# A change to a kernel

A Trainium2 kernel in raw Bass. Each change is traced through the code before it is run; then its result is given, and at the end why.

## The inputs

From the reference program:

~~~python
kernel_name = 'mk_xattn_ffn_d1_seqx_r4_fa3e8d'
~~~

The reference program's inputs, by name, type and shape:

~~~text
x: float32 [8, 256, 512]
fside_S2_0: float32 [256]
ctx_2048: float32 [8, 256, 512]
L0_xattn_k: float32 [32, 512]
L0_ffn_gate_w: float32 [8, 512]
L0_ffn_shared_wg: float32 [704, 512]
L0_ffn_shared_wu: float32 [704, 512]
L0_ffn_shared_wd: float32 [512, 704]
L0_ffn_exp_wg: float32 [8, 352, 512]
L0_ffn_exp_wu: float32 [8, 352, 512]
L0_ffn_exp_wd: float32 [8, 512, 352]
~~~

## The kernel

This version passes the check below. Parts that the changes do not touch are left out, as marked.

~~~python
from contextlib import ExitStack
import concourse.bass as bass
from concourse import mybir
ALU = mybir.AluOpType
ACT = mybir.ActivationFunctionType
AX_X = mybir.AxisListType.X
F32 = mybir.dt.float32
F16 = mybir.dt.float16
I32 = mybir.dt.int32
U32 = mybir.dt.uint32
P = 128
B, S, L = 8, 256, 512
NH = 8
H = S // NH
LB = L // P
HG = 8
G = H // HG
RG = HG * NH
TG = B * RG
Q = TG // P
T = B * S
COLS = B * NH * NH
E = 8
FF = 352
FK = -(-FF // P)
SFF = 704
SM = -(-SFF // P)
HALF = SFF % P
SH_GU = LB * 2 * SFF
SH_W = SH_GU + SM * L
SH_PIECE = 1024
SH_PIECES = -(-SH_W // SH_PIECE)
EX_W = 2 * LB * FF + FK * L
EX_PARTS = 4
EX_PIECE = EX_W // EX_PARTS
TILES = 2 * T // P + E - 1
TURNED_LAST = 2
EROWS = T + P
TROWS = E * EROWS + P
ROW_W = 2 * L + 16
SLOT = slice(L, L + 2)
RING = 4
FRONT = 2 * RING
EPS = 1e-5
ROUTE_SCALE = 2.5
WS = 256.0
SLOTS = -(-TILES // RING) * RING
CONST_W = 4 * P + 20 + SLOTS + Q + 1
KREV = L + P
SPLITS = 3
DVE_LOWS = (0, 1, 3, 5, 6, 7, 8, 9, 11) + tuple(range(2 * HG - 2, H, 2))
DOWN_AT = SM
WARM = 20
def xattn_moe(nc, x, ctx, ctx_hidden, skip, krev, gate_w, shared_w, expert_w, consts, table0, zeros, out):
    split_filters = nc.dram_tensor("split_filters", [H, 2 * KREV], F16).ap()
# ... lines 56 to 60 left out
    pair_words = nc.dram_tensor("pair_rows", [TROWS, ROW_W // 2], I32).ap()
    pair_rows = pair_words.bitcast(F16)
    with ExitStack() as stack:
        def sb(name, shape, dt):
            return stack.enter_context(nc.sbuf_tensor(name, shape, dt))
        def sem(name):
            return stack.enter_context(nc.semaphore(name))
        ps = stack.enter_context(nc.psum_tensor("banks", [P, 8, 512], F32))
        arena = sb("arena", [P, E * EX_W], F32)
        place = [0]
        def carve(words):
            place[0] += words
            return arena[:, place[0] - words:place[0]]
# ... lines 74 to 91 left out
        experts = arena[:, :].bitcast(F16)
        x_tok = [sb(f"x_tok{i}", [P, Q, L], F32) for i in range(2)] + [x_tok2]
        normed_rows = sb("normed", [P, Q * ROW_W // 2], F32)
        normed = normed_rows[:, 0:Q * L].rearrange("p (q l) -> p q l", q=Q)
# ... lines 96 to 104 left out
        stage = [stages[:, 0:EX_PIECE], stages[:, EX_PIECE:2 * EX_PIECE],
                 x_tok[1].rearrange("p q l -> p (q l)")[:, 0:EX_PIECE], mixT[:, 0:EX_PIECE]]
        early = {1: 3 * EX_W, 2: 4 * EX_W, 4: 5 * EX_W}
        pool_expert = 2
        pool_parts = (0, 1)
        def raw_piece(e, c):
            if e in early:
                return arena[:, early[e] + c * EX_PIECE:early[e] + (c + 1) * EX_PIECE]
            return stage[c]
        def high_done(e, c):
            return SH_PIECES + e * EX_PARTS + c + 1
        def low_count(e):
            return EX_PARTS * (e + 1) - (len(pool_parts) if e >= pool_expert else 0)
# ... lines 118 to 122 left out
        ident, block8, before, ones = (con[:, i * P:(i + 1) * P] for i in range(4))
# ... lines 124 to 183 left out
        by_token, by_hidden = ([t[:, EX_PIECE + i * FK * P:EX_PIECE + (i + 1) * FK * P].bitcast(F16) for i in range(2)]
                               for t in (x_tok[1].rearrange("p q l -> p (q l)"), mixT))
        whole = (FK - 1) * P
        hm_tail = slice(FK * P - FF + whole, FK * P)
# ... lines 188 to 228 left out
        mix_done = sem("mix_done")
        v_ready = sem("v_ready")
        skip_ready = sem("skip_ready")
        tokT_ready = sem("tokT_ready")
        tokT_done = sem("tokT_done")
# ... lines 234 to 277 left out
        bank = [ps[:, i, :] for i in range(8)]
        GATE, UP = bank[4], bank[5]
# ... lines 280 to 305 left out
        def turn_bank(name, g, k):
            n = sum(len(list(turns_of(*w))) for w in turn_order[:turn_order.index((name, g))])
            return bank[6 + (n + k) % 2]
        first_bank = bank[4:4 + Q]
        turned_bank = bank[5]
        def tile_bank(slot, half):
            return bank[2 * (slot % 2) + half][:, 0:FF]
        def out_bank(t):
            return bank[4 + (2 + t % 2 if isinstance(t, int) and t >= TILES - TURNED_LAST else 0)]
        def first_rows(half, b2):
            q = slice(2 * half, 2 * half + 2)
            return (x_tok[0][b2 * RG:(b2 + 1) * RG, q, :],
                    x_rows[0].rearrange("(q t) r l -> t r q l", t=2)[b2][:, q, :])
        def backward(raw, parts):
            return bass.AP(raw.tensor, raw.offset + L - 1, [raw.ap[0], [L, parts], [-1, L]])
        def toeplitz(s, part, d):
            return filt[s % 2][:, part * L + d * P:part * L + (d + 1) * P]
        def low_done(s, n=LB - 1):
            on_dve = sum(1 for i in DVE_LOWS if i <= s)
            if s in DVE_LOWS:
                return kvl_by_dve, on_dve + Q - 1
            return kvl_by_pool, LB * (s - on_dve) + n + 1
        def by_tile(v, q):
            c = COLS // Q
            return v.rearrange("p (a t) -> p a t", t=COLS)[:, :, q * c:(q + 1) * c]
        def heads(v):
            return v.rearrange("p (a r) -> p a r", r=RG)
        def gate_up_part(t, at, m):
            dims = [[2 * SFF, LB], [SFF - HALF, 1 if half_tile(m) else 2], [1, P]]
            return bass.AP(t.tensor, t.offset + at + m * P, [t.ap[0]] + dims)
        def shared_width(i):
            return LB * P if i == 0 else SH_PIECE
        def shared_loads(i):
            return 3 if i == DOWN_AT else 2 if 0 < i < DOWN_AT else 1
        def shared_raw(i):
            return shared_stage[i][:, 0:shared_width(i)]
        def as_piece(raw, i):
            return raw if i >= DOWN_AT else raw.rearrange("p (a h c) -> p a h c", a=LB, c=P)
        def shared_piece(i, down, gate_up):
            if i >= DOWN_AT:
                return down[:, (i - DOWN_AT) * SH_PIECE:(i - DOWN_AT + 1) * SH_PIECE]
            return gate_up_part(gate_up, 0, i)
        def down_bank(g, q):
            return bank[q] if g == G - 2 else bank[4 + (q if g == G - 1 else q % 2)]
        def half_tile(m):
            return isinstance(m, int) and m == 0
# ... lines 352 to 356 left out
        def _(sp):
            def load_filter(s):
                sp.wait_ge(filt_ready, s)
                sp.dma_start(filt_raw.rearrange("p (t l) -> p t l", t=2), filters[s]).then_inc(filt_in, 16)
            def load_rows(dst, src, done):
                for b2 in range(2):
                    sp.dma_start(dst[b2 * RG:(b2 + 1) * RG, :, :],
                                 src.rearrange("(q t) r l -> t r q l", t=2)[b2]).then_inc(done, 16)
            def load_context(g):
                sp.wait_ge(skip_done, Q * g)
                load_rows(ctx_tok, ctx_rows[g], ctx_in[g])
            def load_hidden(g):
                sp.dma_start(cT[g % 2], ctx_hidden[g]).then_inc(cT_in[g], 16)
            def store(dst, src, done):
                for b2 in range(2):
                    sp.dma_start(dst.rearrange("(q t) r l -> t r q l", t=2)[b2],
                                 src[b2 * RG:(b2 + 1) * RG, :, :]).then_inc(done, 16)
# ... lines 374 to 389 left out
            def load_piece(e, c):
                done = early_in[e][c] if e in early else stage_in[c]
                sp.dma_start(raw_piece(e, c), expert_w[bass.ds(e, 1), :, c * EX_PIECE:(c + 1) * EX_PIECE]
                             .rearrange("e p n -> (e p) n")).then_inc(done, 16)
            def load_expert(e, *parts):
                for c in parts or range(EX_PARTS):
                    if e not in early:
                        sp.wait_ge(piece_l, low_count(0 if e == 3 else 3 if e == 5 else e - 1) - EX_PARTS + c + 1)
                    load_piece(e, c)
            def turn_rows(g):
                if g > 0:
                    sp.wait_ge(gu_ready, SM * g)
                for q in range(Q):
                    sp.wait_ge(xf_low, Q * g + q + 1)
                    sp.dma_start(xf[:, :, :, q * P:(q + 1) * P].rearrange("p t a c -> p (t a) c"),
                                 kept[g][:, q, 0:2 * L], transpose=True).then_inc(xf_in, 16)
# ... lines 406 to 417 left out
            load_filter(1)
            load_rows(x_tok[1], x_rows[1], x_in[1])
            sp.dma_start(pair_words[E * EROWS:TROWS, SLOT], table0[0:P, :]).then_inc(init_done, 16)
            sp.dma_start(pair_rows[E * EROWS:TROWS, 0:2 * L], zeros.bitcast(F16)).then_inc(init_done, 16)
# ... lines 422 to 442 left out
            for g in range(1, G):
# ... lines 444 to 452 left out
                if g >= 2:
                    sp.wait_ge(base_ready, Q * (g - 1))
                    store(out_rows[g - 2], x_tok[(g - 2) % 3], base_stored)
                if 1 < g < G - 1:
                    load_context(g + 1)
                load_filter(s0 + 4)
                if g == 1:
                    sp.wait_ge(shared_l, 7)
                    load_rows(x_tok[2], x_rows[2], x_in[2])
                elif g == 2:
                    sp.wait_ge(base_stored, 32)
                    load_rows(x_tok[0], x_rows[3], x_in[3])
                for h in range(5, HG + 2):
                    if s0 + h < H:
# ... lines 467 to 480 left out
            sp.wait_ge(base_ready, Q * (G - 1))
            store(out_rows[G - 2], x_tok[(G - 2) % 3], base_stored)
            load_expert(3)
            sp.wait_ge(base_stored, 32 * (G - 1))
# ... lines 485 to 493 left out
            def row_of(t):
                return sp.value_load(tile_row[0:1, bass.ds(t, 1)], min_val=0, max_val=TROWS - P)
            def load_tile(t, slot):
                sp.dma_start(xg[slot], pair_rows[bass.ds(row_of(t), P), 0:2 * L], transpose=True
                             ).then_inc(rows_in[slot], 16)
            def load_ids(t, slot):
                sp.dma_start(ids[slot][:], pair_words[bass.ds(row_of(t), P), SLOT]).then_inc(ids_in[slot], 16)
# ... lines 501 to 510 left out
            def turn_hidden(t, slot):
                if not isinstance(t, int) or t >= 2:
                    sp.wait_ge(r_down, t - 1)
                    if not isinstance(t, int):
                        sp.sem_inc(sp_passed, 1)
                sp.wait_ge(r_hl, t + 1)
                if not isinstance(t, int):
                    sp.sem_inc(sp_passed, 1)
                sp.dma_start(by_hidden[slot].rearrange("p (a t) -> p a t", t=P), by_token[slot], transpose=True
                             ).then_inc(hidden_in[slot], 16)
            for t in range(FRONT):
# ... lines 522 to 524 left out
                if t == 1:
                    load_expert(6, 3)
                    sp.wait_ge(base_ready, Q * G)
                    store(out_rows[G - 1], x_tok[(G - 1) % 3], base_stored)
                elif t >= RING:
                    sp.wait_ge(added[t % 2], 16 * (t // 2 - 1))
# ... lines 531 to 573 left out
            def second_outer(q):
                pool.wait_ge(tokT_done, q + 1)
                pairs_of = B // Q
                to = by_tile(kv[1], q).rearrange("p a (b j i) -> p a b j i", i=NH, j=NH)
                shape = [P, LB, NH, NH]
                for b in range(pairs_of):
                    a = slice(pairs_of * q + b, None, B)
                    v, c = (heads(t)[:, a, NH:2 * NH] for t in (vT[0], cT[0]))
                    last = nc.gpsimd.tensor_tensor(to[:, :, b], v[:, :, None, :].to_broadcast(shape),
                                                   c[:, :, :, None].to_broadcast(shape), ALU.mult)
                last.then_inc(kv_ready, 1)
            def first_inverse_root(half):
                q = slice(2 * half, 2 * half + 2)
                pool.wait_ge(first_var, half + 1)
                nc.gpsimd.tensor_tensor(rstd[:, q], var_eps[:, q], minus_half[:, q], ALU.pow).then_inc(first_rstd, 1)
            def low_parts(s):
                if s not in DVE_LOWS:
                    pool.wait_ge(kvh_ready, s + Q)
                    for lb in range(LB):
                        c = slice(lb * COLS, (lb + 1) * COLS)
                        nc.gpsimd.tensor_tensor(kvl[s % SPLITS][:, c], kv[s % 2][:, c], kvh[s % SPLITS][:, c],
                                                ALU.subtract).then_inc(kvl_by_pool, 1)
            def inverse_root(n):
                pool.wait_ge(var_ready, n)
                nc.gpsimd.tensor_tensor(rstd[:], var_eps[:], minus_half[:], ALU.pow).then_inc(rstd_ready, 1)
            def place(q, k):
                return bass.IndirectOffsetOnAxis(ap=row[:, q, k:k + 1], axis=0)
# ... lines 601 to 613 left out
            def piece(i):
                pool.wait_ge(piece_h, i + 1)
                nc.gpsimd.tensor_tensor(shared_piece(i, d_l, gu_l), as_piece(shared_raw(i), i),
                                        shared_piece(i, d_h, gu_h), ALU.subtract).then_inc(shared_l, 1)
            def expert_low(e, c):
                pool.wait_ge(piece_h, high_done(e, c))
                at, raw = e * (2 * EX_W) + c * EX_PIECE, raw_piece(e, c)
                for i in range(2):
                    w = slice(i * EX_PIECE // 2, (i + 1) * EX_PIECE // 2)
                    last = nc.gpsimd.tensor_tensor(experts[:, at + EX_W:at + EX_W + EX_PIECE][:, w], raw[:, w],
                                                   experts[:, at:at + EX_PIECE][:, w], ALU.subtract)
                last.then_inc(piece_l_pool, 1)
# ... lines 626 to 677 left out
            def before_of(t):
                return pool.value_load(tile_prev[0:1, bass.ds(t, 1)], min_val=16, max_val=16 * TILES)
# ... lines 680 to 692 left out
        def _(pe):
            turn = [0]
            def take():
                k = turn[0]
                turn[0] += 1
                if k >= 2:
                    pe.wait_ge(*turn_read[k - 2])
                return bank[6 + k % 2]
            def split_products(dst, w, x, n, first=0, end=None):
                for k in range(first, end or n):
                    (wh, wl), (xh, xl) = w(k), x(k)
                    nc.tensor.matmul(dst, wh, xh, start=(k == 0), stop=False)
                    nc.tensor.matmul(dst, wh, xl, start=False, stop=False)
                    last = nc.tensor.matmul(dst, wl, xh, start=False, stop=(k == n - 1))
                return last
# ... lines 708 to 720 left out
            def transpose_tile(dst, src, done):
                for lb in range(LB):
                    last = nc.tensor.transpose(dst[:, lb * P:(lb + 1) * P], src(lb), ident)
                last.then_inc(done, 1)
            def prepare(g, tiles=range(Q)):
                for q in tiles:
                    t = take()
                    pe.wait_ge(v_ready, Q * g + q + 1)
                    transpose_tile(t, lambda lb: normed[:, q, lb * P:(lb + 1) * P], tokT_ready)
            def skip_sum(g, q):
                t = take()
                pe.wait_ge(skip_ready, Q * g + q + 1)
                nc.tensor.matmul(t, block8, skipped[q % 2][:], start=True, stop=True).then_inc(skipsum_ready, 1)
            def mix_out(g, tiles=range(Q)):
                pe.wait_ge(mix_done, HG * (g + 1))
                for q in tiles:
                    transpose_tile(take(), lambda lb: mixT[:, lb * TG + q * P:lb * TG + (q + 1) * P], outT_ready)
            def logits(g):
                turn[0] += Q
                t = take()
                pe.wait_ge(xf_in, 16 * Q * (g + 1))
                pe.wait_ge(gate_split_l, 1)
                for q in range(Q):
                    last = split_products(
                        t[:, q * E:(q + 1) * E],
                        lambda lb: (xfh[:, lb, q * P:(q + 1) * P], xfl[:, lb, q * P:(q + 1) * P]),
                        lambda lb: (gate_h[:, lb * E:(lb + 1) * E], gate_l[:, lb * E:(lb + 1) * E]), LB)
                last.then_inc(logit_ready, 1)
            def ranks(g):
                t = take()
                pe.wait_ge(picked_ready, g + 1)
                nc.tensor.matmul(t[:, 0:(Q + 1) * E], before16, picked[:].rearrange("p q e -> p (q e)"), start=True, stop=False)
                for k in range(Q):
                    last = nc.tensor.matmul(t[:, (k + 1) * E:(Q + 1) * E].rearrange("p (q e) -> p q e", e=E), ones16,
                                            picked[:, k:k + 1, :].to_broadcast([P, Q - k, E]), start=False,
                                            stop=(k == Q - 1))
                last.then_inc(rank_ready, 1)
# ... lines 758 to 766 left out
                    def weights(lb):
                        c = bass.ds(lb * 2 * SFF + half * (SFF - HALF) + m * P, P)
                        return gu_h[:, c], gu_l[:, c]
# ... lines 770 to 772 left out
            def down_products(g, q, first=0, end=SM):
                dst, c = down_bank(g, q), slice(q * P, (q + 1) * P)
                for k in range(first, end):
                    w = slice(k * L, (k + 1) * L)
                    nc.tensor.matmul(dst, hTh[:, k, c], d_h[:, w], start=(k == 0), stop=False)
                    if half_tile(k):
                        last = nc.tensor.matmul(dst, hTh[0:HALF, k, c], d_l[0:HALF, w], start=False, stop=False)
                    else:
                        nc.tensor.matmul(dst, hTl[:, k, c], d_h[:, w], start=False, stop=False)
                        last = nc.tensor.matmul(dst, hTh[:, k, c], d_l[:, w], start=False, stop=(k == SM - 1))
                return last
# ... lines 784 to 811 left out
            for q in range(Q):
                pe.wait_ge(v_ready, q + 1)
                transpose_tile(first_bank[q], lambda lb: normed[:, q, lb * P:(lb + 1) * P], tokT_ready)
            first_convolve()
# ... lines 816 to 884 left out
            def weights_of(t):
                return pe.value_load(tile_w[0:1, bass.ds(t, 1)], min_val=0, max_val=(E - 1) * 2 * EX_W)
            def need_of(t):
                return pe.value_load(tile_need[0:1, t:t + 1], min_val=low_count(pool_expert), max_val=low_count(E - 1))
# ... lines 889 to 911 left out
            def tile_hidden(t):
                pe.wait_ge(r_hl, t)
                pe.wait_ge(r_hm, t + 1)
                for k in range(FK):
                    last = nc.tensor.transpose(turned_bank[:, k * P:(k + 1) * P], hm[:, k * P:(k + 1) * P], ident)
                last.then_inc(r_hT, 1)
# ... lines 918 to 960 left out
        def _(act):
            def turn_filter(s):
                act.wait_ge(filt_in, 16 * s)
                if s >= 2:
                    act.wait_ge(conv_ready, LB * (s - 1))
                nc.scalar.activation(filt[s % 2].rearrange("p (t l) -> p t l", t=2), backward(filt_raw, 2), ACT.Copy
                                     ).then_inc(filt_ready, 1)
            def high_parts(s):
                act.wait_ge(kv_ready, LB * s)
                if s >= SPLITS:
                    act.wait_ge(conv_ready, LB * (s - SPLITS + 1))
                nc.scalar.activation(kvh[s % SPLITS], kv[s % 2], ACT.Copy).then_inc(kvh_ready, 1)
            def first_filter_high():
                act.wait_ge(first_filt_in, 16)
                nc.scalar.activation(filt[0][:, 0:L].rearrange("p (t l) -> p t l", t=1),
                                     backward(filt_raw.bitcast(F32), 1), ACT.Copy, scale=WS).then_inc(first_filt_high, 1)
            def first_turned(q):
                act.wait_ge(tokT_ready, q + 1)
                nc.scalar.copy(vT[0].rearrange("p (a t) -> p a t", a=LB)[:, :, q * P:(q + 1) * P],
                               first_bank[q].rearrange("p (a t) -> p a t", a=LB)).then_inc(tokT_done, 1)
            def first_high_parts(q):
                act.wait_ge(first_kv, q + 1)
                nc.scalar.activation(by_tile(kvh[0], q), by_tile(kv[0], q), ACT.Copy).then_inc(kvh_ready, 1)
            def next_parts(s):
                if s < H:
                    turn_filter(s)
                if s + 1 < H:
                    high_parts(s + 1)
            def layer_norm(src, done, tiles=range(Q)):
                for q in tiles:
                    nc.scalar.activation(normed[:, q, :], src[:, q, :], ACT.Identity, bias=shift[:, q:q + 1],
                                         scale=rstd[:, q:q + 1]).then_inc(done, 1)
            def values(g):
                act.wait_ge(v_shift_ready, g)
                act.wait_ge(skip_ready, Q * g)
                layer_norm(x_tok[g % 3], v_ready)
            def turned(g, tiles=range(Q)):
                if g >= 2:
                    act.wait_ge(mix_done, HG * (g - 1))
                for q in tiles:
                    act.wait_ge(tokT_ready, Q * g + q + 1)
                    nc.scalar.copy(vT[g % 2].rearrange("p (a t) -> p a t", a=LB)[:, :, q * P:(q + 1) * P],
                                   turn_bank("prep", g, q).rearrange("p (a t) -> p a t", a=LB)
                                   ).then_inc(tokT_done, 1)
            def feed_norm(g):
                act.wait_ge(shift_ready, g + 1)
                if g == 0:
                    act.wait_ge(shared_l, 6)
                elif g < G - 1:
                    act.wait_ge(rows_sent, 16 * 2 * Q * g)
                for q in range(Q):
                    if q >= 2:
                        act.wait_ge(xf_low, Q * g + q - 1)
                    x, by = x_tok[g % 3][:, q, :], dict(bias=shift[:, q:q + 1], scale=rstd[:, q:q + 1])
                    nc.scalar.activation(turn_bank("feed", g, q), x, ACT.Identity, **by).then_inc(xf_ready, 1)
                    nc.scalar.activation(kept[g][:, q, 0:L], x, ACT.Identity, **by).then_inc(xf_high, 1)
            def load_sigmoid(g):
                nc.scalar.activation(unused[:, 2 * g:2 * g + 1], ident[:, 0:1], ACT.Sigmoid)
            def load_silu(g):
                nc.scalar.activation(unused[:, 2 * g + 1:2 * g + 2], ident[:, 0:1], ACT.Silu)
            def scores(g):
                act.wait_ge(logit_ready, g + 1)
                nc.scalar.activation(score[:], turn_bank("xf", g, 0)[:, 0:Q * E].rearrange("p (q e) -> p q e", e=E),
                                     ACT.Sigmoid, scale=1 / WS).then_inc(score_ready, 1)
            def gated(g, m, gate=GATE):
                gated_silu(g, m, gate)
                gated_high(g, m)
            def gated_silu(g, m, gate=GATE):
                act.wait_ge(gu_ready, SM * g + m + 1)
                p = slice(0, HALF if half_tile(m) else P)
                if g == 0 and m in (1, 2):
                    act.wait_ge(skipsum_ready, Q + 2 * m)
                nc.scalar.activation(silu[p, :], gate[p, :], ACT.Silu, scale=1 / WS).then_inc(silu_ready, 1)
            def gated_high(g, m):
                p = slice(0, HALF if half_tile(m) else P)
                act.wait_ge(hm_done, SM * g + m + 2)
                if g > 0:
                    act.wait_ge(down_ready, Q * g)
                elif m == 2:
                    act.wait_ge(shared_l, SH_PIECES)
                nc.scalar.copy(hTh[p, bass.ds(m, 1), :].rearrange("p o t -> p (o t)"), hm[p, :]).then_inc(hh_ready, 1)
            def expert(e, *parts):
                for c in parts or range(EX_PARTS):
                    high = experts[:, e * (2 * EX_W) + c * EX_PIECE:e * (2 * EX_W) + (c + 1) * EX_PIECE]
                    if e == 3 and c == 0:
                        act.wait_ge(piece_l, low_count(1))
                    elif e == 4 and c == 0:
                        act.wait_ge(piece_l_pool, len(pool_parts))
                        act.wait_ge(piece_l, low_count(pool_expert))
                    elif e == 5 and c == 0:
                        act.wait_ge(piece_l, low_count(4))
                    if e in early:
                        act.wait_ge(early_in[e][c], 16)
                    else:
                        act.wait_ge(stage_in[c], 16 * (1 + [0, 3, 5, 6, 7].index(e)))
                    nc.scalar.activation(high, raw_piece(e, c), ACT.Copy, scale=WS).then_inc(piece_h, 1)
            def expert_for_pool(e, c):
                act.wait_ge(early_in[e][c], 16)
                raw = raw_piece(e, c)
                at = e * (2 * EX_W) + c * EX_PIECE
                nc.scalar.activation(experts[:, at:at + EX_PIECE], raw, ACT.Copy, scale=WS)
                nc.scalar.activation(raw, raw, ACT.Copy, scale=WS).then_inc(piece_h, 1)
            def shared(i):
                act.wait_ge(shared_in[i], 16 * shared_loads(i))
                raw = shared_raw(i)
                nc.scalar.activation(shared_piece(i, d_h, gu_h), as_piece(raw, i), ACT.Copy, scale=WS)
                nc.scalar.activation(raw, raw, ACT.Copy, scale=WS).then_inc(piece_h, 1)
            for half in range(2):
                act.dma_start(*first_rows(half, 1)).then_inc(first_x_in[half], 16)
            act.dma_start(filt_raw.bitcast(F32), first_filter).then_inc(first_filt_in, 16)
            act.dma_start(con[:, 4 * P:CONST_W], consts[:, 4 * P:CONST_W]).then_inc(small_const_in, 16)
            act.wait_ge(filt_all_in, 16)
            nc.scalar.activation(filt_split[:, 0:KREV], filt_all, ACT.Copy, scale=WS).then_inc(filt_split_h, 1)
            nc.scalar.activation(filt_all, filt_all, ACT.Copy, scale=WS).then_inc(filt_split_h, 1)
            act.wait_ge(first_shift, 1)
            layer_norm(x_tok[0], v_ready, range(0, 2))
            act.wait_ge(first_shift, 2)
            layer_norm(x_tok[0], v_ready, range(2, Q))
            first_filter_high()
            for q in range(Q):
                first_high_parts(q)
                first_turned(q)
            high_parts(1)
            next_parts(1)
            act.wait_ge(small_in, 32)
            nc.scalar.activation(gate_h[:], gate_raw[:], ACT.Copy, scale=WS).then_inc(gate_split_h, 1)
            shared_at = {(0, 3): [0], (0, 4): [1], (0, 5): [2], (0, 6): [3], (0, 7): [4], (0, 8): [5], (1, 1): [6]}
            for g in range(G):
                s0 = g * HG
                for h in range(1, HG + 1):
                    if g == G - 1 and h == HG - 1:
                        break
                    if g == 1 and h == 2:
                        turn_filter(s0 + h + 1)
                        shared(7)
                        high_parts(s0 + h + 2)
                        shared(8)
                        load_sigmoid(0)
                        continue
                    for i in shared_at.get((g, h), ()):
                        shared(i)
                    if g == 0 and 5 <= h <= 6:
                        turned(1, range(2 * h - 10, 2 * h - 8))
                    elif g == 1 and h == 3:
                        scores(0)
                        load_silu(0)
                        gated(0, 0)
                        next_parts(s0 + h + 1)
                        continue
                    elif g == 1 and h in (4, HG):
                        turn_filter(s0 + h + 1)
                        gated(0, h - 3)
                        high_parts(s0 + h + 2)
                        continue
                    elif g == 1 and h == 5:
                        next_parts(s0 + h + 1)
                        values(2)
                        gated(0, 2)
                        turned(2, range(0, 2))
                        continue
                    elif g == 1 and h == 6:
                        turn_filter(s0 + h + 1)
                        turned(2, range(2, Q))
                        gated(0, 3)
                        high_parts(s0 + h + 2)
                        continue
                    elif g == 2 and h == 5:
                        turn_filter(s0 + h + 1)
                        gated_silu(1, 2)
                        high_parts(s0 + h + 2)
                        gated_high(1, 2)
                        turned(3, range(0, 2))
                        continue
                    elif g == 2 and h == 6:
                        turned(3, range(2, Q))
                        gated_silu(1, 3)
                        turn_filter(s0 + h + 1)
                        gated_high(1, 3)
                        high_parts(s0 + h + 2)
                        continue
                    if g > 0 and h == 3:
                        turn_filter(s0 + h + 1)
                        scores(g - 1)
                        load_silu(g - 1)
                        high_parts(s0 + h + 2)
                        gated(g - 1, 0)
                        continue
                    next_parts(s0 + h + 1)
                    if g == 0:
                        if h == 3:
                            values(1)
                    elif h == 1:
                        feed_norm(g - 1)
                    elif h == 2:
                        load_sigmoid(g - 1)
                    elif h > 3:
                        gated(g - 1, h - 3)
                        if 1 < g < G - 1 and h == 4:
                            values(g + 1)
            act.wait_ge(mix_done, H)
            expert(0, 0)
            gated_silu(G - 2, SM - 2)
            expert(0, 1)
            gated_high(G - 2, SM - 2)
            expert(0, 2)
            gated(G - 2, SM - 1)
            feed_norm(G - 1)
            expert(0, 3)
            expert(1)
            load_sigmoid(G - 1)
            expert_for_pool(pool_expert, 0)
            expert_for_pool(pool_expert, 1)
# ... lines 1173 to 1187 left out
            def tile_silu(t, slot):
                act.wait_ge(r_gate, t + 1)
                nc.scalar.activation(silu[:, 0:FF], tile_bank(slot, 0), ACT.Silu, scale=1 / WS).then_inc(r_silu, 1)
            def tile_out(t, slot, n):
                act.wait_ge(ids_in[slot], 16 * n)
                act.wait_ge(r_down, t + 1)
                if n > 1 if isinstance(n, int) else True:
                    act.wait_ge(added[slot % 2], 16 * ((RING // 2) * (n - 2) + slot // 2 + 1))
                nc.scalar.activation(yg[slot], out_bank(t), ACT.Copy, scale=ids[slot][:, 1:2].bitcast(F32)
                                     ).then_inc(r_y, 1)
            def tile_high(t, slot, n):
                act.wait_ge(r_hm, t + 1)
                if not isinstance(n, int) or n > 0:
                    act.wait_ge(hidden_in[slot], 16 * n)
                nc.scalar.copy(by_token[slot][:, 0:FK * P], hm[:, 0:FK * P]).then_inc(r_hh, 1)
            def tile_turned_high(t, slot):
                act.wait_ge(r_hT, t - (TILES - TURNED_LAST) + 1)
                nc.scalar.copy(by_hidden[slot][:, 0:FK * P], turned_bank[:, 0:FK * P]).then_inc(r_hh, 1)
# ... lines 1206 to 1228 left out
        def _(dve):
            steps = [0]
            def link(*ins):
                for i in ins:
                    i.then_inc(dve_step, 1)
                    steps[0] += 1
                dve.wait_ge(dve_step, steps[0])
            def filter_low():
                dve.wait_ge(filt_split_h, 2)
                nc.vector.tensor_tensor(filt_split[:, KREV:2 * KREV], filt_all, filt_split[:, 0:KREV], ALU.subtract
                                        ).then_inc(filt_split_l, 1)
            def first_moments(half):
                tiles, q2 = range(2 * half, 2 * half + 2), slice(2 * half, 2 * half + 2)
                dve.wait_ge(first_x_in[half], 32)
                link(*[nc.vector.bn_stats(stats[:, q, :], x_tok[0][:, q, :]) for q in tiles])
                link(*[nc.vector.bn_aggr(meanvar[:, q, :], stats[:, q, :]) for q in tiles])
                nc.vector.tensor_scalar(var_eps[:, q2], meanvar[:, q2, 1], EPS, None, ALU.add).then_inc(first_var, 1)
            def first_shift_by(half):
                q = slice(2 * half, 2 * half + 2)
                dve.wait_ge(first_rstd, half + 1)
                nc.vector.scalar_tensor_tensor(out=shift[:, q], in0=meanvar[:, q, 0], scalar=-1.0, in1=rstd[:, q],
                                               op0=ALU.mult, op1=ALU.mult).then_inc(first_shift, 1)
            def first_filter_low():
                dve.wait_ge(first_filt_high, 1)
                one = "p (t l) -> p t l"
                nc.vector.scalar_tensor_tensor(out=filt[0][:, L:2 * L].rearrange(one, t=1),
                                               in0=backward(filt_raw.bitcast(F32), 1), scalar=WS,
                                               in1=filt[0][:, 0:L].rearrange(one, t=1), op0=ALU.mult, op1=ALU.subtract
                                               ).then_inc(filt_ready, 1)
            def first_outer(q):
                dve.wait_ge(tokT_ready, q + 1)
                dve.wait_ge(cT_in[0], 16)
                pairs_of = B // Q
                v = first_bank[q].rearrange("p (a b r) -> p a b r", a=LB, b=pairs_of)[:, :, :, 0:NH]
                c = heads(cT[0])[:, :, 0:NH]
                to = by_tile(kv[0], q).rearrange("p a (b j i) -> p a b j i", i=NH, j=NH)
                shape = [P, LB, NH, NH]
                for b in range(pairs_of):
                    a = slice(pairs_of * q + b, None, B)
                    last = nc.vector.tensor_tensor(to[:, :, b], v[:, :, b, None, :].to_broadcast(shape),
                                                   c[:, a, :, None].to_broadcast(shape), ALU.mult)
                last.then_inc(first_kv, 1)
            def first_low(q):
                dve.wait_ge(kvh_ready, q + 1)
                nc.vector.tensor_tensor(by_tile(kvl[0], q), by_tile(kv[0], q), by_tile(kvh[0], q), ALU.subtract
                                        ).then_inc(kvl_by_dve, 1)
            def low_parts(s):
                if s in DVE_LOWS:
                    dve.wait_ge(kvh_ready, s + Q)
                    nc.vector.tensor_tensor(kvl[s % SPLITS], kv[s % 2], kvh[s % SPLITS], ALU.subtract
                                            ).then_inc(kvl_by_dve, 1)
            def finish(s, h, g):
                products(s, h, g)
                total(s, h)
            def products(s, h, g, blocks=range(LB)):
                if s > 0:
                    dve.wait_ge(mix_done, s)
                for n in blocks:
                    dve.wait_ge(conv_ready, LB * s + n + 1)
                    c = heads(cT[g % 2])[:, n * B:(n + 1) * B, h * NH:(h + 1) * NH]
                    nc.vector.tensor_tensor(
                        prod[:, n * COLS:(n + 1) * COLS].rearrange("p (b j i) -> p b j i", i=NH, j=NH),
                        bank[n].rearrange("p (b j i) -> p b j i", i=NH, j=NH),
                        c[:, :, None, :].to_broadcast([P, B, NH, NH]), ALU.mult).then_inc(prod_done, 1)
            def total(s, h):
                dve.wait_ge(prod_done, LB * s + LB)
                nc.vector.tensor_reduce(heads(mixT)[:, :, h * NH:(h + 1) * NH],
                                        prod.rearrange("p (a j i) -> p a j i", i=NH, j=NH), AX_X, ALU.add
                                        ).then_inc(mix_done, 1)
            def tile_moments(src, tiles):
                link(*[nc.vector.bn_stats(stats[:, q, :], src[:, q, :]) for q in tiles])
            def moments(src, tiles=range(Q)):
                tile_moments(src, tiles)
                link(*[nc.vector.bn_aggr(meanvar[:, q, :], stats[:, q, :]) for q in range(Q)])
                nc.vector.tensor_scalar(var_eps[:], meanvar[:, :, 1], EPS, None, ALU.add).then_inc(var_ready, 1)
            def shift_by(done):
                nc.vector.scalar_tensor_tensor(out=shift[:], in0=meanvar[:, :, 0], scalar=-1.0, in1=rstd[:],
                                               op0=ALU.mult, op1=ALU.mult).then_inc(done, 1)
            def value_moments(g):
                dve.wait_ge(x_in[g], 32)
                moments(x_tok[g % 3])
            def values(g):
                dve.wait_ge(rstd_ready, 2 * g - 1)
                shift_by(v_shift_ready)
            def skip_product(g, q):
                if q >= 2:
                    dve.wait_ge(skipsum_ready, Q * g + q - 1)
                if g > 0:
                    dve.wait_ge(hl_ready, SM * (g - 2) + 4 + q // 2 if g > 1 else 1 + q // 2)
                dve.wait_ge(v_ready, Q * g + q + 1)
                dve.wait_ge(ctx_in[g], 32)
                nc.vector.scalar_tensor_tensor(out=skipped[q % 2][:], in0=ctx_tok[:, q, :], scalar=skip_col[:, g:g + 1],
                                               in1=normed[:, q, :], op0=ALU.mult, op1=ALU.mult).then_inc(skip_ready, 1)
            def skip_term(g, q):
                dve.wait_ge(skipsum_ready, Q * g + q + 1)
                t, r = turn_bank("skip", g, q), x_tok[g % 3][:, q, :]
                link(nc.vector.tensor_tensor(t, t, ctx_tok[:, q, :], ALU.mult))
                nc.vector.tensor_tensor(r, t, r, ALU.add).then_inc(skip_done, 1)
            def feed_low(g, tiles=range(Q)):
                for q in tiles:
                    dve.wait_ge(xf_ready, Q * g + q + 1)
                    dve.wait_ge(xf_high, Q * g + q + 1)
                    nc.vector.tensor_tensor(kept[g][:, q, L:2 * L], turn_bank("feed", g, q), kept[g][:, q, 0:L],
                                            ALU.subtract).then_inc(xf_low, 1)
# ... lines 1333 to 1345 left out
            def pairs(g):
                pair_places(g)
                pair_weights(g)
# ... lines 1349 to 1365 left out
            def pair_weights(g):
                link(nc.vector.tensor_scalar(wsum[:], wsum[:], 1e-20, None, ALU.add))
                link(nc.vector.reciprocal(winv[:], wsum[:]))
                link(nc.vector.tensor_tensor(wtop[:], top[:, :, 0:2], winv[:, :, None].to_broadcast([P, Q, 2]), ALU.mult))
                slots = (first_slot[g], second_slot[:])
                link(*[nc.vector.tensor_scalar(slots[k][:, :, 1], wtop[:, :, k], ROUTE_SCALE / WS, None, ALU.mult)
                       for k in range(2)], nc.vector.tensor_copy(slots[0][:, :, 0].bitcast(I32), tok_ids[:]))
                nc.vector.tensor_copy(slots[1][:, :, 0].bitcast(I32), tok_ids[:]).then_inc(pair_ready, 1)
# ... lines 1374 to 1379 left out
                link(nc.vector.tensor_tensor_scan(n_end[:], ones[0:1, 0:E], n_f[:], 0.0, ALU.mult, ALU.add))
                link(nc.vector.scalar_tensor_tensor(out=t_no[:], in0=tile_no, scalar=float(-TILES),
                                                    in1=n_end[:, E - 1:E].to_broadcast([1, SLOTS]), op0=ALU.add, op1=ALU.add))
                shape = [1, SLOTS, E]
                link(nc.vector.tensor_tensor(past[:], t_no[:, :, None].to_broadcast(shape),
                                             n_end[:, None, :].to_broadcast(shape), ALU.is_ge),
                     nc.vector.tensor_scalar(t_empty[:], t_no[:], 0.0, float(E * EROWS), ALU.is_lt, ALU.mult),
                     nc.vector.tensor_scalar(tile_prev[:], tile_no, 1.0, None, ALU.add))
            def tile_rows():
                shape = [1, SLOTS, E]
                link(nc.vector.tensor_tensor(past_n[:], past[:], n_f[:, None, :].to_broadcast(shape), ALU.mult),
                     nc.vector.tensor_reduce(t_exp[:], past[:], AX_X, ALU.add),
                     nc.vector.tensor_tensor(t_no[:], t_no[:], t_empty[:], ALU.add),
                     nc.vector.tensor_scalar(tile_prev[:], tile_prev[:], 1, None, ALU.arith_shift_right))
                link(nc.vector.tensor_reduce(t_start, past_n[:], AX_X, ALU.add),
                     nc.vector.scalar_tensor_tensor(out=t_row[:], in0=t_exp[:], scalar=float(EROWS // P), in1=t_no[:],
                                                    op0=ALU.mult, op1=ALU.add),
                     nc.vector.tensor_tensor(t_empty[:], t_empty[:], t_exp[:], ALU.add))
                link(nc.vector.tensor_tensor(t_row[:], t_row[:], t_start, ALU.subtract),
                     nc.vector.tensor_scalar(tile_w[:], t_exp[:], float(E - 1), float(2 * EX_W), ALU.min, ALU.mult),
                     nc.vector.tensor_scalar(tile_need[:], t_exp[:], 2.0, float(E - 1), ALU.max, ALU.min))
                follows = slice(1, SLOTS)
                link(nc.vector.tensor_scalar(tile_need[:], tile_need[:], float(EX_PARTS),
                                             float(low_count(pool_expert) - pool_expert * EX_PARTS), ALU.mult, ALU.add),
                     nc.vector.tensor_tensor(t_exp[:, follows], t_exp[:, follows], t_empty[:, 0:SLOTS - 1], ALU.is_equal),
                     nc.vector.tensor_copy(t_start, tile_prev[:]))
                link(nc.vector.tensor_tensor(t_start[:, follows], t_start[:, follows], t_exp[:, follows], ALU.subtract))
                all_landed = float(16 * ((TILES - 1) // 2))
                link(nc.vector.tensor_scalar(tile_prev[:], t_start, 16.0, None, ALU.mult),
                     nc.vector.tensor_scalar(last_two[:], t_start[:, TILES - 2:TILES], -1.0, float((TILES - 1) // 2),
                                             ALU.mult, ALU.add))
                link(nc.vector.tensor_tensor(last_own[:], last_two[:, 0:1], last_two[:, 1:2], ALU.mult))
                link(nc.vector.tensor_scalar(last_own[:], last_own[:], -16.0, all_landed, ALU.mult, ALU.add))
                nc.vector.tensor_scalar(tile_row[:], t_row[:], float(E * EROWS // P), float(P), ALU.min, ALU.mult
                                        ).then_inc(tiles_ready, 1)
            def gated(g, m, up=UP):
                gated_product(g, m, up)
                gated_low(g, m)
            def gated_product(g, m, up=UP):
                dve.wait_ge(silu_ready, SM * g + m + 1)
                if not isinstance(m, int) or SM * g + m > 0:
                    dve.wait_ge(hl_ready, SM * g + m)
                p = slice(0, HALF if half_tile(m) else P)
                if half_tile(m):
                    up = GATE[HALF:2 * HALF, :]
                nc.vector.scalar_tensor_tensor(out=hm[p, :], in0=up, scalar=1 / WS, in1=silu[p, :], op0=ALU.mult,
                                               op1=ALU.mult).then_inc(hm_done, 1)
            def gated_low(g, m):
                dve.wait_ge(hh_ready, SM * g + m + 1)
                p = slice(0, HALF if half_tile(m) else P)
                one = "p o t -> p (o t)"
                low = hTh[HALF:2 * HALF, 0:1, :] if half_tile(m) else hTl[p, bass.ds(m, 1), :]
                nc.vector.tensor_tensor(low.rearrange(one), hm[p, :], hTh[p, bass.ds(m, 1), :].rearrange(one), ALU.subtract
                                        ).then_inc(hl_ready, 1)
            def add_shared(g, q):
                dve.wait_ge(down_ready, Q * g + q + 1)
                r = x_tok[g % 3][:, q, :]
                nc.vector.scalar_tensor_tensor(out=r, in0=down_bank(g, q), scalar=1 / WS, in1=r, op0=ALU.mult,
                                               op1=ALU.add).then_inc(base_ready, 1)
            def mixed_tile(g, q):
                dve.wait_ge(outT_ready, Q * g + q + 1)
                r = x_tok[g % 3][:, q, :]
                nc.vector.scalar_tensor_tensor(out=r, in0=turn_bank("out", g, q), scalar=1 / WS, in1=r,
                                               op0=ALU.mult, op1=ALU.add).then_inc(x1_done, 1)
            def mixed_moments(g, second=False):
                dve.wait_ge(x1_done, Q * g + (Q if second else 2))
                if second:
                    moments(x_tok[g % 3], range(2, Q))
                else:
                    tile_moments(x_tok[g % 3], range(0, 2))
            def mixed(g):
                mixed_tile(g, 0)
                mixed_tile(g, 1)
                mixed_moments(g)
                mixed_tile(g, 2)
                mixed_tile(g, 3)
                mixed_moments(g, True)
            def mixed_shift(g):
                dve.wait_ge(rstd_ready, 2 * g + 2 if g < G - 1 else 2 * G - 1)
                shift_by(shift_ready)
            def expert_piece(e, c):
                at = e * (2 * EX_W) + c * EX_PIECE
                dve.wait_ge(piece_h, high_done(e, c))
                nc.vector.scalar_tensor_tensor(
                    out=experts[:, bass.ds(at + EX_W, EX_PIECE)], in0=raw_piece(e, c), scalar=WS,
                    in1=experts[:, bass.ds(at, EX_PIECE)], op0=ALU.mult, op1=ALU.subtract).then_inc(piece_l, 1)
            def expert(e, *parts):
                for c in parts or range(EX_PARTS):
                    expert_piece(e, c)
            first_moments(0)
            first_moments(1)
            first_shift_by(0)
            filter_low()
            first_shift_by(1)
            first_outer(0)
            first_outer(1)
            first_filter_low()
            first_low(0)
            first_outer(2)
            first_low(1)
            first_outer(3)
            first_low(2)
            first_low(3)
            dve.wait_ge(small_const_in, 16)
            dve.wait_ge(masks_in, 16)
            nc.vector.tensor_copy(next_row[:], first_row).then_inc(hm_done, 1)
            nc.vector.tensor_copy(masks16[:], con[:, 2 * P:4 * P])
            nc.vector.tensor_scalar(picked[:, Q, :], iota8, 0.0, None, ALU.mult)
            skip_product(0, 0)
            skip_product(0, 1)
            products(0, 0, 0, range(0, LB - 1))
            low_parts(1)
            products(0, 0, 0, range(LB - 1, LB))
            total(0, 0)
            skip_term(0, 0)
            skip_product(0, 2)
            skip_term(0, 1)
            skip_product(0, 3)
            for h in range(1, HG):
                low_parts(h + 1)
                finish(h, h, 0)
                if h == 1:
                    value_moments(1)
                elif h == 2:
                    values(1)
                    skip_term(0, 2)
                    skip_term(0, 3)
                elif h == 3:
                    dve.wait_ge(gate_split_h, 1)
                    nc.vector.scalar_tensor_tensor(out=gate_l[:], in0=gate_raw[:], scalar=WS, in1=gate_h[:],
                                                   op0=ALU.mult, op1=ALU.subtract).then_inc(gate_split_l, 1)
            for g in range(1, G):
                s0 = g * HG
                if g == 1:
                    products(s0, 0, g, range(0, LB - 1))
                    low_parts(s0 + 1)
                    products(s0, 0, g, range(LB - 1, LB))
                    mixed_tile(0, 0)
                    mixed_tile(0, 1)
                    mixed_tile(0, 2)
                    dve.wait_ge(outT_ready, Q * g)
                    total(s0, 0)
                    mixed_tile(0, 3)
                    mixed_moments(0)
                    mixed_moments(0, True)
                    products(s0 + 1, 1, g, range(0, 1))
                elif g == 2:
                    low_parts(s0 + 1)
                    products(s0, 0, g)
                    mixed(g - 1)
                    add_shared(g - 2, 0)
                    total(s0, 0)
                    add_shared(g - 2, 1)
                else:
                    low_parts(s0 + 1)
                    products(s0, 0, g)
                    mixed_tile(g - 1, 0)
                    mixed_tile(g - 1, 1)
                    mixed_moments(g - 1)
                    mixed_tile(g - 1, 2)
                    dve.wait_ge(outT_ready, Q * g)
                    total(s0, 0)
                    add_shared(g - 2, 0)
                    mixed_tile(g - 1, 3)
                    add_shared(g - 2, 1)
                    mixed_moments(g - 1, True)
                mixed_shift(g - 1)
                low_parts(s0 + 2)
                if g > 1:
                    feed_low(g - 1)
                    add_shared(g - 2, 2)
                    add_shared(g - 2, 3)
                if g == 1:
                    products(s0 + 1, 1, g, range(1, LB))
                    feed_low(0, range(0, 1))
                    total(s0 + 1, 1)
                    feed_low(0, range(1, 3))
                    products(s0 + 2, 2, g, range(0, 1))
                    low_parts(s0 + 3)
                    feed_low(0, range(3, Q))
                    products(s0 + 2, 2, g, range(1, LB))
                    total(s0 + 2, 2)
                else:
                    finish(s0 + 1, 1, g)
                    low_parts(s0 + 3)
                    finish(s0 + 2, 2, g)
                low_parts(s0 + 4)
                if g == 1:
                    products(s0 + 3, 3, g, range(0, LB - 1))
                gated(g - 1, 0)
# ... lines 1570 to 1654 left out
            def tile_gated(t, slot):
                if not isinstance(t, int) or t > 0:
                    dve.wait_ge(r_hl, t)
                dve.wait_ge(r_gu, t + 1)
                dve.wait_ge(r_silu, t + 1)
                up = tile_bank(slot, 1)
                nc.vector.scalar_tensor_tensor(out=hm[:, 0:whole], in0=up[:, 0:whole], scalar=1 / WS,
                                               in1=silu[:, 0:whole], op0=ALU.mult, op1=ALU.mult)
                nc.vector.scalar_tensor_tensor(out=hm[:, hm_tail], in0=up[:, whole:FF], scalar=1 / WS,
                                               in1=silu[:, whole:FF], op0=ALU.mult, op1=ALU.mult).then_inc(r_hm, 1)
            def tile_low(t, slot):
                dve.wait_ge(r_hm, t + 1)
                dve.wait_ge(r_hh, t + 1)
                nc.vector.tensor_tensor(by_token[slot][:, FK * P:2 * FK * P], hm[:, 0:FK * P],
                                        by_token[slot][:, 0:FK * P], ALU.subtract).then_inc(r_hl, 1)
            def tile_turned_low(t, slot):
                dve.wait_ge(r_hh, t + 1)
                nc.vector.tensor_tensor(by_hidden[slot][:, FK * P:2 * FK * P], turned_bank[:, 0:FK * P],
                                        by_hidden[slot][:, 0:FK * P], ALU.subtract).then_inc(r_hl, 1)
# ... lines 1674 to 1710 left out
def kernel(x, fside_S2_0, ctx_2048, L0_xattn_k, L0_ffn_gate_w, L0_ffn_shared_wg, L0_ffn_shared_wu, L0_ffn_shared_wd,
# ... lines 1712 to 1715 left out
    def rows(w, n):
        w = w.reshape(*w.shape[:-2], n, P, w.shape[-1])
        w = np.moveaxis(w, -3, -2)
        return w.reshape(*w.shape[:-2], n * w.shape[-1])
    def padded(w, n):
        return np.concatenate([w, np.zeros((*w.shape[:-1], n - w.shape[-1]), w.dtype)], -1)
# ... lines 1722 to 1733 left out
    arrays = {
        "x": a["x"], "ctx": a["ctx"],
        "ctx_hidden": a["ctx"].reshape(B, G, RG, LB, P).transpose(1, 4, 3, 0, 2).reshape(G, P, LB * TG),
        "skip": np.tile(a["skip"].reshape(G, RG).T, (2, 1)),
# ... lines 1738 to 1745 left out
    args = [nc.dram_tensor(k, v.shape, mybir.dt.from_np(v.dtype), kind="ExternalInput").ap() for k, v in arrays.items()]
    out = nc.dram_tensor("out", (T + P, L), F32, kind="ExternalOutput").ap()
# ... lines 1748 to 1751 left out
~~~

## The check

Each version is built for the chip and then run in the instruction-level simulator with its race detector on. The run must end, and the outputs must be finite and agree with the reference within bounds. A version can fail by a data race, a semaphore race, a deadlock, NaN or inf, wrong values, a read of memory that it has not written, or a refusal by the build. The simulator fills memory that was never written with NaN and refuses most reads of bytes that still belong to an earlier tile.

## Change 1, to the kernel above

~~~diff
--- before.py
+++ after.py
@@ -1074,12 +1074,17 @@
             nc.scalar.activation(filt_all, filt_all, ACT.Copy, scale=WS).then_inc(filt_split_h, 1)
             act.wait_ge(first_shift, 1)
             layer_norm(x_tok[0], v_ready, range(0, 2))
+            first_turned(0)
+            first_turned(1)
+            first_filter_high()
+            first_high_parts(0)
             act.wait_ge(first_shift, 2)
-            layer_norm(x_tok[0], v_ready, range(2, Q))
-            first_filter_high()
-            for q in range(Q):
+            layer_norm(x_tok[0], v_ready, range(2, 3))
+            first_high_parts(1)
+            layer_norm(x_tok[0], v_ready, range(3, Q))
+            for q in range(2, Q):
+                first_turned(q)
                 first_high_parts(q)
-                first_turned(q)
             high_parts(1)
             next_parts(1)
             act.wait_ge(small_in, 32)
@@ -1467,16 +1472,16 @@
                 for c in parts or range(EX_PARTS):
                     expert_piece(e, c)
             first_moments(0)
+            filter_low()
+            first_shift_by(0)
             first_moments(1)
-            first_shift_by(0)
-            filter_low()
+            first_outer(0)
             first_shift_by(1)
-            first_outer(0)
             first_outer(1)
             first_filter_low()
             first_low(0)
+            first_low(1)
             first_outer(2)
-            first_low(1)
             first_outer(3)
             first_low(2)
             first_low(3)
~~~

### Trace

1. The hunks, in the diff's order.
   - ACT hunk: `first_turned(0)` and `first_turned(1)` now follow the first pair of norms. `first_filter_high()` and `first_high_parts(0)` precede `act.wait_ge(first_shift, 2)`. Norm 2, `first_high_parts(1)` and norm 3 follow, then for q=2,3 `first_turned(q)` comes before `first_high_parts(q)`. It touches banks 4..7, vT[0], kvh[0], kv[0], filt[0], normed, and semaphores tokT_done, kvh_ready, first_filt_high, v_ready.
   - DVE hunk: `filter_low()` and `first_shift_by(0)` precede `first_moments(1)`, `first_outer(0)` precedes `first_shift_by(1)`, and `first_low(1)` precedes `first_outer(2)`. It touches filt_split, shift, stats, meanvar, kv[0], kvl[0], first_kv, kvl_by_dve.

2. Does the start deadlock? ACT raises filt_split_h to 2 before any wait on DVE, so `filter_low` is served. `first_shift_by(0)` needs first_rstd 1, which Pool gives after first_var 1 from `first_moments(0)`. Pool's top-level order is left out. Previously tokT_done 1 could not come before first_shift 2, so both roots had to precede `second_outer(0)` on Pool, and that order still works. No cycle appears here.

3. Run the interleaving. ACT raises v_ready to 2, PE transposes into banks 4 and 5, and tokT_ready reaches 2. ACT copies tiles 0 and 1, then needs first_kv 1, which `first_outer(0)` gives before `first_shift_by(1)`. Then first_shift 2 allows norm 2. `first_high_parts(1)` needs first_kv 2, and `first_outer(1)` needs only tokT_ready 2. DVE's `first_filter_low` finds first_filt_high at 1; `first_low(0)` and `first_low(1)` need kvh_ready 1 and 2. Then tokT_ready 3 and 4 follow norms 2 and 3, and the last trip ends with first_kv 4 and kvh_ready 4. No hang.

4. Are counts and statistics intact? `kvh_ready` still rises in q order, and `low_done(0)` gives 1 + 4 - 1 = 4 on kvl_by_dve, matching four `first_low` calls. Half 1 of stats, meanvar, rstd and shift occupies columns 2:4, while ACT reads columns 0:2 for norms 0 and 1. `link` still counts its own increments in DVE order. These places close.

5. Who orders the two readers of `first_bank[q]`? `first_bank = bank[4:4 + Q]`, so tile 0 is bank 4. DVE's `first_outer(0)` waits `tokT_ready, 1` and `cT_in[0], 16`, then reads bank 4 through `v`. ACT's `first_turned(0)` waits only `tokT_ready, 1` and reads the same bank over all 128 partitions. Before the change, `first_high_parts(q)` waited `first_kv, q + 1`, which `first_outer(q)` raises on its last instruction, and `first_turned(q)` followed it on ACT. Thus DVE's read was finished first. Now `first_turned(0)` and `first_turned(1)` run before any first_kv wait. DVE waits on nothing raised by `first_turned(0)` before `first_outer(0)`. The Trainium skill's PSUM page says ScalarE and VectorE accessing one bank and quadrant together collide, read against read included. The pair is unordered.

6. Is that only tile 0? For tile 1, `first_outer(1)` follows `first_shift_by(1)`, but that waits on Pool's first_rstd, not tokT_done, so nothing orders it with `first_turned(1)` on bank 5. For tiles 2 and 3, `first_turned(q)` again comes ahead of the first_kv q+1 wait, and `first_outer(2)` waits only tokT_ready 3 in addition to earlier work. Banks 6 and 7 are exposed too.

7. Did the removed order carry another dependency? Pool's `second_outer(q)` waits only `tokT_done, q + 1`, yet reads `cT[0]` as well as `vT[0]`. Formerly tokT_done followed first_kv, raised after DVE had waited `cT_in[0], 16`, so the load of cT[0] was covered transitively. Now tokT_done 1 and 2 no longer imply that load. Inside the function no line waits cT_in; a top-level Pool wait may lie in the lines left out, so this fault is likely but not certain.

8. Are the remaining writes safe? kvh[0] tile q is still written after first_kv q+1, and kvl[0] after kvh_ready q+1. filt[0]'s high half precedes `first_filter_low` through first_filt_high. The lines of `first_convolve` are partly left out, but the semaphores it could wait on keep their totals.

9. Weighing: the bank 4 overlap comes first and rests on printed waits alone. The missing cT[0] order gives a second possible race of the same class. Neither values nor progress fail earlier. The forecast is a data race reported as an ACT/DVE conflict on a PSUM bank, or on cT[0].

Verdict before the run: it fails with a data race (chance of passing: 8 in 100).

### Result

The version failed with a data race.

~~~text
PsumBankConflict: PSUM bank conflict (core 0): DVE READ(banks) and the earlier Activation READ(banks) both use PSUM bank 4, partitions 0-31, and nothing orders them: the earlier instruction is Activation instruction #9 and engine DVE is only synchronized with Activation instructions through #7.
Prior Instruction I-7437 : ACT TensorCopy wait:S[tokT_ready]>=1 out=[dt.float32@arena_set+12288:[[34816, 128], [512, 4], [1, 128]]] in=[dt.float32@banks_set+2048:[[4096, 128], [1, 512]]]  update:S[tokT_done]++1
Current Instruction I-8175 : DVE TensorTensor wait:S[cT_in0]>=16 out=[dt.float32@arena_set:[[34816, 128], [512, 4], [1, 64]]] in=[dt.float32@banks_set+2048:[[4096, 128], [128, 4], [0, 8], [1, 8]], dt.float32@arena_set+16384:[[34816, 128], [512, 4], [1, 8], [0, 8]]] op=AluOpType.mult 
~~~

## Trying a fix

Step 5 found this: ACT instruction #9, the `tokT_done` copy, and the DVE multiply of `first_outer(0)` share bank 4, while DVE knows ACT only through #7. `first_turned` must itself wait for `first_kv`, which also restores steps 6 and 7's orders without moving calls.

~~~diff
--- before.py
+++ after.py
@@ -976,4 +976,5 @@
                                      backward(filt_raw.bitcast(F32), 1), ACT.Copy, scale=WS).then_inc(first_filt_high, 1)
             def first_turned(q):
+                act.wait_ge(first_kv, q + 1)
                 act.wait_ge(tokT_ready, q + 1)
                 nc.scalar.copy(vT[0].rearrange("p (a t) -> p a t", a=LB)[:, :, q * P:(q + 1) * P],
~~~

Each copy now follows `first_outer(q)`, so all four banks have ordered readers, and `tokT_done` again implies that `cT[0]` has landed. The new risk is a cycle at tile 1: `first_outer(1)` needs Pool's second root and `tokT_ready` 2, neither of which needs ACT's later norms. Tiles 2 and 3 have their norms earlier. No count changes. The left-out Pool order and the statistics reordering leave a small risk. Chance of passing: 88 in 100.

The patched version passed the check.

The run confirms that `first_kv` orders each bank's two readers without a hang in the simulator; the patched version was not run on a chip. The patch cures the fault. It gives up the overlap of each tile's copy with that tile's outer product, and part of the early start: `first_turned(1)` now waits for `first_kv` 2, raised after `first_shift_by(1)`, so `first_filter_high()` and `first_high_parts(0)` no longer run ahead of the second shift. Whether `cT[0]` was a second fault stays untested. The code printed shows no other place to mend.

## Why change 1 failed

In the first passing kernel `first_high_parts(q)` stood before `first_turned(q)`, and its `act.wait_ge(first_kv, q + 1)` held ACT until the last multiply of `first_outer(q)` had completed.

The deciding rule is in the Trainium skill's PSUM page: two engines on one bank and quadrant at the same time collide, reads against reads included. By that page a chip whose accesses overlap raises `PSUM_COLLISION` and colliding reads mostly return wrong data; not run here.

The trace in hindsight. Step 5 decided it. Recounted: Q is 4, `low_done(0)` gives 1 + 4 - 1 = 4, and tiles 0 to 3 use banks 4 to 7.

Step 6's further pairs on banks 5 to 7 follow from the printed waits but were not reported; the patched version orders all of them. Step 7's second fault rests on Pool lines left out and remains unsettled by the message. The patched version does not have it: `tokT_done` again follows `first_kv`, and DVE waits for `cT_in[0]` before raising that. Steps 2 and 8 also touched left-out lines. The failing run did not test the no-hang finding of step 3; the patched version ran to its end, with the added waits in place.

To carry over. When a PSUM read on ScalarE is moved ahead of a wait on VectorE's progress, check whether that wait also kept it apart from VectorE's reads of the same bank and quadrant, since two reads at the same time collide there too. List as well what consumers of the moved instruction's semaphore gained from that wait.
